# A change to a kernel

A Trainium2 kernel in raw Bass. Each change is traced through the code before it is run; then its result is given, and at the end why.

## The inputs

From the reference program:

~~~python
kernel_name = 'mk_flamingo_gated_d1_seqx_r4_6cda47'
~~~

The reference program's inputs, by name, type and shape:

~~~text
x: float32 [16, 256, 512]
ctx_2048: float32 [16, 256, 512]
g_xattn: float32 [1]
g_ffn: float32 [1]
L0_xattn_time_decay: float32 [512]
L0_xattn_time_first: float32 [512]
L0_ffn_gate_w: float32 [8, 512]
L0_ffn_wd: float32 [8, 128, 512]
L0_ffn_bd: float32 [8, 128]
L0_ffn_wu: float32 [8, 512, 128]
L0_ffn_bu: float32 [8, 512]
L0_ffn_ws_d: float32 [128, 512]
L0_ffn_bs_d: float32 [128]
L0_ffn_ws_u: float32 [512, 128]
L0_ffn_bs_u: float32 [512]
~~~

## The kernel

This version passes the check below.

~~~python
import numpy as np
import concourse.bass as bass
from concourse import mybir
from contextlib import ExitStack
B, T, C = 16, 256, 512
NE, BOT = 8, 128
P = 128
NH = NE + 1
GT = 512
SEQS = GT // T
NG = B * T // GT
NT = GT // P
NC = C // P
XS = 3
GATE = NC * NE
KB = 3 * NE + 3
SLOT = T + 1
EPS = 1e-5
O_ID = 0
O_BD = O_ID + P
O_TD = O_BD + NH
O_TF = O_TD + NC
O_GX = O_TF + NC
O_GF = O_GX + 1
O_IOTA = O_GF + 1
O_LOROW = O_IOTA + NE
O_HISIGN = O_LOROW + 1
O_SEL = O_HISIGN + 1
O_GW = O_SEL + NE
N_SMALL = O_GW + GATE
NW = NH * NC * BOT // C
RING = 4
def build(nc, x, ctx, smalls, bias_rows, w_down, w_up, out):
    F32, F32R, U32 = mybir.dt.float32, mybir.dt.float32r, mybir.dt.uint32
    ACT = mybir.ActivationFunctionType
    ALU = mybir.AluOpType
    x_d = x.rearrange("(g t p) c -> g t p c", t=NT, p=P)
    ctx_d = ctx.rearrange("(g t p) c -> g t p c", t=NT, p=P)
    out_d = out.rearrange("(g t p) c -> g t p c", t=NT, p=P)
    stack = ExitStack()
    with stack:
        def sb(name, shape, dt=F32):
            return stack.enter_context(nc.sbuf_tensor(name, shape, dt))
        def ps(name, shape):
            return stack.enter_context(nc.psum_tensor(name, shape, F32))
        def sem(name):
            return stack.enter_context(nc.semaphore(name))
        wd_hi = sb("wd_hi", [P, GATE + NH * NC * BOT], F32R)
        wd_lo = sb("wd_lo", [P, GATE + NH * NC * BOT], F32R)
        wu_hi = sb("wu_hi", [P, NH, C], F32R)
        wu_lo = sb("wu_lo", [P, NH, C], F32R)
        h_hi = sb("h_hi", [P, NH, GT], F32R)
        h_lo = sb("h_lo", [P, NH, GT], F32R)
        n_hi = sb("n_hi", [P, NC, GT], F32R)
        n_lo = sb("n_lo", [P, NC, GT], F32R)
        xs = sb("xs", [P, XS, NT, C])
        pk = sb("pk", [P, NT, C])
        cv = sb("cv", [P, NT, C])
        nd = sb("nd", [P, NC, 2, SEQS, SLOT])
        gl = sb("gl", [P, 2, GT])
        combT = sb("combT", [KB, GT], F32R)
        bias_r = sb("bias_r", [KB, C], F32R)
        sm = sb("sm", [P, N_SMALL])
        sel = sb("sel", [KB, NE], F32R)
        decay = sb("decay", [P, NC])
        s_old = sb("s_old", [P, NC])
        s_new = sb("s_new", [P, NC])
        tmp4 = sb("tmp4", [P, NC])
        tg = sb("tg", [P, 4])
        bn = sb("bn", [P, NT, 6])
        mv1 = sb("mv1", [P, NT, 2])
        ve1 = sb("ve1", [P, NT])
        rs1 = sb("rs1", [P, NT])
        nm1 = sb("nm1", [P, NT])
        bn2 = sb("bn2", [P, NT, 6])
        mv2 = sb("mv2", [P, NT, 2])
        ve2 = sb("ve2", [P, NT])
        rs2 = sb("rs2", [P, NT])
        nm2 = sb("nm2", [P, NT])
        mhalf = sb("mhalf", [P, NT])
        lg = sb("lg", [P, NT, NE])
        top = sb("top", [P, NT, 8])
        topi = sb("topi", [P, NT, 8], U32)
        gap = sb("gap", [P, NT])
        th = sb("th", [P, NT])
        wt = sb("wt", [P, 2, NT])
        oh = sb("oh", [P, 2, NT, NE])
        comb = sb("comb", [P, NT, KB], F32R)
        down_ps = ps("down_ps", [P, 2, GT])
        up_ps = ps("up_ps", [P, 2, C])
        work_ps = ps("work_ps", [P, 4, C])
        ident = sm[:, O_ID:O_ID + P]
        ident_k = sm[0:NE, O_ID:O_ID + NE]
        recip = cv
        bias_raw = xs[0:KB, 2, NT - 1, :]
        logit_sb = gl[0:NE, 1, :]
        def stage(n):
            return gl[:, 0, :] if n % RING == RING - 1 else xs[:, 2, n % RING, :]
        def down_at(i):
            return work_ps[:, 2, :] if i == NH - 1 else down_ps[:, i % 2, :]
        def normed(t):
            return nd[:, t, 1, :, 0:T]
        def normed_cols(t, c):
            s, at = c * P // T, c * P % T
            return nd[:, t, 1, s, at:at + P]
        def y_cols(c, t):
            s, at = t * P // T, t * P % T
            return nd[:, c, 0, s, at:at + P]
        def halves(ap):
            return ap.rearrange("p (s t) -> p s t", s=SEQS)
        small_in = sem("small_in")
        bias_in = sem("bias_in")
        w_in = [sem(f"w_in{n}") for n in range(RING)]
        x_in = [sem(f"x_in{t}") for t in range(NT)]
        ctx_in = [sem(f"ctx_in{t}") for t in range(NT)]
        slot_free = [sem(f"slot_free{t}") for t in range(NT)]
        w_hi = sem("w_hi")
        wd_split = sem("wd_split")
        wu_split = sem("wu_split")
        u_split = sem("u_split")
        tanh_done = sem("tanh_done")
        decay_step = sem("decay_step")
        scales_done = sem("scales_done")
        tg_done = sem("tg_done")
        const_step = sem("const_step")
        bn1_step = sem("bn1_step")
        ve1_done = sem("ve1_done")
        rs1_done = sem("rs1_done")
        nm1_done = sem("nm1_done")
        p_done = sem("p_done")
        pv_done = sem("pv_done")
        t_done = sem("t_done")
        sc_done = sem("sc_done")
        scan_done = sem("scan_done")
        nd_done = sem("nd_done")
        ln_done = sem("ln_done")
        r0_done = sem("r0_done")
        dr_done = sem("dr_done")
        r1_done = sem("r1_done")
        y_done = sem("y_done")
        yT_done = sem("yT_done")
        x1_done = sem("x1_done")
        bn2_step = sem("bn2_step")
        ve2_done = sem("ve2_done")
        rs2_done = sem("rs2_done")
        nm2_done = sem("nm2_done")
        hn_done = sem("hn_done")
        hT_done = sem("hT_done")
        n_hi_done = sem("n_hi_done")
        n_lo_done = sem("n_lo_done")
        logit_done = sem("logit_done")
        logit_out = sem("logit_out")
        lgT_done = sem("lgT_done")
        gate_step = sem("gate_step")
        th_done = sem("th_done")
        combT_ps = sem("combT_ps")
        combT_sb = sem("combT_sb")
        cb_done = sem("cb_done")
        down_done = sem("down_done")
        gelu_done = sem("gelu_done")
        mult_done = sem("mult_done")
        h_hi_done = sem("h_hi_done")
        h_lo_done = sem("h_lo_done")
        up_done = sem("up_done")
        fin_done = sem("fin_done")
        GS = 20
        CONSTS = 10
        block = stack.enter_context(nc.Block())
        def early(eng, value):
            if not isinstance(value, int):
                eng.compute_val(value)
            return value
        def over_groups(eng, body):
            with eng.Fori(0, NG // XS) as turn:
                for j in range(XS):
                    body(turn * XS + j, j, True, True)
            body(NG - 2, (NG - 2) % XS, True, False)
            body(NG - 1, (NG - 1) % XS, False, False)
        @block.sync
        def _(sp):
            def load_x(g, slot, t):
                sp.dma_start(xs[:, slot, t, :], x_d[g, t, :, :]).then_inc(x_in[t], 16)
            def load_ctx(g, t):
                sp.dma_start(cv[:, t, :], ctx_d[g, t, :, :]).then_inc(ctx_in[t], 16)
            def load_weights(n):
                if n >= RING:
                    m = n - RING
                    if m < NW:
                        sp.wait_ge(wd_split, m + 1)
                    else:
                        sp.wait_ge(wu_split, m - NW + 1)
                src = w_down[:, n * C:(n + 1) * C] if n < NW else w_up[:, (n - NW) * C:(n - NW + 1) * C]
                sp.dma_start(stage(n), src).then_inc(w_in[n % RING], 16)
            for t in range(NT):
                load_x(0, 0, t)
            sp.dma_start(sm[:, :], smalls).then_inc(small_in, 16)
            for t in range(NT):
                load_ctx(0, t)
            sp.dma_start(bias_raw, bias_rows).then_inc(bias_in, 16)
            for n in range(NW):
                load_weights(n)
            for t in range(NT):
                load_x(1, 1, t)
            for n in range(NW, 2 * NW):
                load_weights(n)
            for t in range(NT):
                sp.wait_ge(y_done, t + 1)
                load_ctx(1, t)
            sp.wait_ge(wu_split, NW)
            sp.wait_ge(const_step, CONSTS)
            for t in range(NT):
                sp.sem_inc(slot_free[t], 16)
            def body(g, slot, more, ahead):
                if ahead:
                    free, loaded = early(sp, g * 16 + 16), early(sp, g * 16 + 32)
                    for t in range(NT):
                        sp.wait_ge(slot_free[t], free)
                        sp.wait_ge(x_in[t], loaded)
                        load_x(g + 2, (slot + 2) % XS, t)
                    for t in range(NT):
                        sp.wait_ge(y_done, g * NC + NC + t + 1)
                        load_ctx(g + 2, t)
                for t in range(NT):
                    sp.wait_ge(fin_done, g * NT + t + 1)
                    sp.dma_start(out_d[g, t, :, :], xs[:, slot, t, :]).then_inc(slot_free[t], 16)
            over_groups(sp, body)
            for t in range(NT):
                sp.wait_ge(slot_free[t], NG * 16 + 16)
        @block.tensor
        def _(pe):
            def transpose_chunk(G, c, first=False):
                pe.wait_ge(p_done, G * NT + NT)
                pe.wait_ge(pv_done, G * NT + NT)
                if c < 2 and not first:
                    pe.wait_ge(n_hi_done, G * NC)
                    pe.wait_ge(n_lo_done, G * NC)
                    pe.wait_ge(gate_step, G * GS - GS + 5)
                if c >= 2:
                    pe.wait_ge(nd_done, G * NC + c - 1)
                pair = 2 * (c % 2)
                for s, src in enumerate((cv, pk)):
                    for t in range(NT):
                        last = nc.tensor.transpose(work_ps[:, pair + s, t * P:(t + 1) * P],
                                                   src[:, t, c * P:(c + 1) * P], ident)
                last.then_inc(t_done, 1)
            def transpose_y(G):
                pe.wait_ge(y_done, G * NC + NC)
                pe.wait_ge(gelu_done, G * NH)
                for t in range(NT):
                    for c in range(NC):
                        last = nc.tensor.transpose(work_ps[:, t, c * P:(c + 1) * P], y_cols(c, t), ident)
                    last.then_inc(yT_done, 1)
            def transpose_normed(G):
                pe.wait_ge(hn_done, G * NT + NT)
                for c in range(NC):
                    for t in range(NT):
                        last = nc.tensor.transpose(work_ps[:, c, t * P:(t + 1) * P], normed_cols(t, c), ident)
                    last.then_inc(hT_done, 1)
            def gate(G):
                pe.wait_ge(n_hi_done, G * NC + NC)
                pe.wait_ge(n_lo_done, G * NC + NC)
                k = 0
                for w, n in ((wd_hi, n_hi), (wd_hi, n_lo), (wd_lo, n_hi)):
                    for c in range(NC):
                        last = nc.tensor.matmul(work_ps[:, 3, :], w[:, c * NE:c * NE + P], n[:, c, :],
                                                start=(k == 0), stop=(k == 3 * NC - 1))
                        k += 1
                last.then_inc(logit_done, 1)
                copied = early(pe, G + 1)
                pe.wait_ge(small_in, 16)
                pe.wait_ge(logit_out, copied)
                for t in range(NT):
                    last = nc.tensor.transpose(work_ps[:, 3, t * NE:(t + 1) * NE],
                                               logit_sb[:, t * P:(t + 1) * P], ident_k)
                last.then_inc(lgT_done, 1)
            def down(g, i, more):
                if i == 0:
                    pe.wait_ge(n_hi_done, g * NC + NC)
                    pe.wait_ge(n_lo_done, g * NC + NC)
                if i == NH - 1:
                    if more:
                        pe.wait_ge(nd_done, g * NC + 2 * NC)
                elif i >= 2:
                    pe.wait_ge(gelu_done, g * NH + i - 1)
                k = 0
                for w, n in ((wd_hi, n_hi), (wd_hi, n_lo), (wd_lo, n_hi)):
                    for c in range(NC):
                        at = GATE + (i * NC + c) * BOT
                        last = nc.tensor.matmul(down_at(i), w[:, at:at + BOT], n[:, c, :],
                                                start=(k == 0), stop=(k == 3 * NC - 1))
                        k += 1
                last.then_inc(down_done, 1)
            def comb_transpose(g):
                pe.wait_ge(gate_step, g * GS + GS)
                for t in range(NT):
                    last = nc.tensor.transpose(up_ps[0:KB, 1, t * P:(t + 1) * P],
                                               comb[:, t, :].bitcast(F32), ident)
                last.then_inc(combT_ps, 1)
            def comb_spread(g, i):
                if i <= 2:
                    pe.wait_ge(combT_sb, g + 1)
                else:
                    pe.wait_ge(mult_done, g * NH + i - 1)
                nc.tensor.matmul(up_ps[:, (i + 1) % 2, :], sel[:, i - 1:i].to_broadcast([KB, P]), combT[:, :],
                                 start=True, stop=True).then_inc(cb_done, 1)
            def up(g, t, between=None):
                if t < 2:
                    pe.wait_ge(mult_done, g * NH + NH - 1 + t)
                else:
                    pe.wait_ge(fin_done, g * NT + t - 1)
                cols = slice(t * P, (t + 1) * P)
                nc.tensor.matmul(up_ps[:, t % 2, :], combT[:, cols], bias_r[:, :], start=True, stop=False)
                for i in range(NH):
                    if i == NH // 2 and between:
                        between()
                    if t == 0:
                        pe.wait_ge(h_hi_done, g * NH + i + 1)
                        pe.wait_ge(h_lo_done, g * NH + i + 1)
                    for k, (h, w) in enumerate(((h_hi, wu_hi), (h_hi, wu_lo), (h_lo, wu_hi))):
                        last = nc.tensor.matmul(up_ps[:, t % 2, :], h[:, i, cols], w[:, i, :],
                                                start=False, stop=(i == NH - 1 and k == 2))
                last.then_inc(up_done, 1)
            pe.wait_ge(small_in, 16)
            for c in range(NC):
                transpose_chunk(0, c, first=True)
            transpose_y(0)
            transpose_normed(0)
            pe.wait_ge(wd_split, NW)
            pe.wait_ge(const_step, CONSTS)
            gate(0)
            def body(g, slot, more, ahead):
                for i in range(NH):
                    down(g, i, more)
                    if more and i in (0, 1, 2, 4):
                        transpose_chunk(g + 1, (0, 1, 2, None, 3)[i])
                    if i == 0:
                        comb_transpose(g)
                    else:
                        comb_spread(g, i)
                up(g, 0)
                up(g, 1)
                up(g, 2, (lambda: transpose_y(g + 1)) if more else None)
                up(g, 3)
                if more:
                    transpose_normed(g + 1)
                    gate(g + 1)
            pe.wait_ge(wu_split, NW)
            over_groups(pe, body)
        @block.scalar
        def _(act):
            def exp_k(G, slot, t):
                act.wait_ge(nm1_done, G + 1)
                act.wait_ge(t_done, G * NC)
                nc.scalar.activation(pk[:, t, :], xs[:, slot, t, :], ACT.Exp, bias=nm1[:, t:t + 1],
                                     scale=rs1[:, t:t + 1]).then_inc(p_done, 1)
            def scan_copy(G, c):
                act.wait_ge(t_done, G * NC + c + 1)
                act.wait_ge(hT_done, G * NC)
                pair = 2 * (c % 2)
                nc.scalar.activation(nd[:, c, :, :, 1:SLOT],
                                     work_ps[:, pair:pair + 2, :].rearrange("p k (s t) -> p k s t", s=SEQS),
                                     ACT.Copy, scale=s_old[:, c:c + 1]).then_inc(sc_done, 1)
            def first_reciprocals(G):
                for c in range(NC):
                    act.wait_ge(nd_done, G * NC + c + 1)
                    act.wait_ge(t_done, G * NC + NC)
                    nc.scalar.activation(halves(recip[:, c, :]), nd[:, c, 1, :, 0:T], ACT.Ln).then_inc(ln_done, 1)
                for c in range(NC):
                    act.wait_ge(ln_done, G * NC + c + 1)
                    nc.scalar.activation(recip[:, c, :], recip[:, c, :], ACT.Exp, scale=-1.0).then_inc(r0_done, 1)
            def norm(G, slot, t):
                act.wait_ge(nm2_done, 2 * G + t // 2 + 1)
                act.wait_ge(y_done, G * NC + NC)
                nc.scalar.activation(normed(t), halves(xs[:, slot, t, :]), ACT.Identity, bias=nm2[:, t:t + 1],
                                     scale=rs2[:, t:t + 1]).then_inc(hn_done, 1)
            def norm_hi(G, c):
                act.wait_ge(hT_done, G * NC + c + 1)
                act.wait_ge(down_done, G * NH)
                nc.scalar.activation(n_hi[:, c, :], work_ps[:, c, :], ACT.Copy).then_inc(n_hi_done, 1)
            def gate_act(G):
                act.wait_ge(logit_done, G + 1)
                act.wait_ge(h_lo_done, G * NH)
                nc.scalar.activation(logit_sb, work_ps[0:NE, 3, :], ACT.Copy).then_inc(logit_out, 1)
                act.wait_ge(gate_step, G * GS + 6)
                nc.scalar.activation(th[:, :], gap[:, :], ACT.Tanh, scale=0.5).then_inc(th_done, 1)
            def comb_copy(g):
                act.wait_ge(combT_ps, g + 1)
                nc.scalar.activation(combT[:, :], up_ps[0:KB, 1, :], ACT.Copy).then_inc(combT_sb, 1)
            def gelu(g, i):
                act.wait_ge(down_done, g * NH + i + 1)
                if i == 1:
                    act.wait_ge(lgT_done, g + 1)
                if i >= 2:
                    act.wait_ge(h_lo_done, g * NH + i - 1)
                nc.scalar.activation(gl[:, i % 2, :], down_at(i), ACT.Gelu,
                                     bias=sm[:, O_BD + i:O_BD + i + 1]).then_inc(gelu_done, 1)
            def block_hi(g, i):
                act.wait_ge(mult_done, g * NH + i + 1)
                nc.scalar.activation(h_hi[:, i, :], gl[:, i % 2, :], ACT.Copy).then_inc(h_hi_done, 1)
            def weight_hi(n):
                act.wait_ge(w_in[n % RING], 16 * (n // RING + 1))
                dst = wd_hi[:, GATE + n * C:GATE + (n + 1) * C] if n < NW else wu_hi[:, n - NW, :]
                nc.scalar.activation(dst, stage(n), ACT.Copy).then_inc(w_hi, 1)
            def second_half(G, slot):
                for t in range(NT):
                    norm(G, slot, t)
                for c in range(NC):
                    norm_hi(G, c)
                gate_act(G)
            act.wait_ge(small_in, 16)
            nc.scalar.activation(th[:, 0:2], sm[:, O_GX:O_GX + 2], ACT.Tanh).then_inc(tanh_done, 1)
            nc.scalar.activation(tmp4[:, :], sm[:, O_TD:O_TD + NC], ACT.Exp).then_inc(decay_step, 1)
            act.wait_ge(decay_step, 1)
            nc.scalar.activation(decay[:, :], tmp4[:, :], ACT.Exp, scale=-1.0).then_inc(decay_step, 1)
            act.wait_ge(u_split, 2)
            nc.scalar.activation(s_old[:, :], s_old[:, :], ACT.Exp, scale=-1.0).then_inc(scales_done, 1)
            nc.scalar.activation(s_new[:, :], s_new[:, :], ACT.Exp).then_inc(scales_done, 1)
            for t in range(NT):
                exp_k(0, 0, t)
            act.wait_ge(scales_done, 2)
            for c in range(NC):
                scan_copy(0, c)
                weight_hi(c)
            first_reciprocals(0)
            for n in range(NC, NW):
                weight_hi(n)
            for t in range(NT):
                exp_k(1, 1, t)
            second_half(0, 0)
            for n in range(NW, 2 * NW):
                weight_hi(n)
            act.wait_ge(wu_split, NW)
            def body(g, slot, more, ahead):
                for i in range(6):
                    gelu(g, i)
                    if i == 0:
                        comb_copy(g)
                    else:
                        block_hi(g, i - 1)
                    if more and i in (1, 2, 3, 5):
                        scan_copy(g + 1, (None, 0, 1, 2, None, 3)[i])
                for i in range(6, NH):
                    gelu(g, i)
                    block_hi(g, i - 1)
                block_hi(g, NH - 1)
                if more:
                    first_reciprocals(g + 1)
                if ahead:
                    for t in range(NT):
                        exp_k(g + 2, (slot + 2) % XS, t)
                if more:
                    second_half(g + 1, (slot + 1) % XS)
            over_groups(act, body)
        @block.vector
        def _(dve):
            V = nc.vector
            def stats1(G, slot):
                for t in range(NT):
                    dve.wait_ge(x_in[t], G * 16 + 16)
                    V.bn_stats(bn[:, t, :], xs[:, slot, t, :]).then_inc(bn1_step, 1)
                measured = early(dve, G * 2 * NT + NT)
                dve.wait_ge(x_in[0], 16)
                dve.wait_ge(bn1_step, measured)
                for t in range(NT):
                    V.bn_aggr(mv1[:, t, :], bn[:, t, :]).then_inc(bn1_step, 1)
                dve.wait_ge(bn1_step, G * 2 * NT + 2 * NT)
                V.tensor_scalar(ve1[:, :], mv1[:, :, 1], EPS, None, ALU.add).then_inc(ve1_done, 1)
            def shift1(G):
                dve.wait_ge(rs1_done, G + 1)
                dve.wait_ge(p_done, G * NT)
                V.scalar_tensor_tensor(nm1[:, :], mv1[:, :, 0], -1.0, rs1[:, :], ALU.mult,
                                       ALU.mult).then_inc(nm1_done, 1)
            def scan(G, c):
                dve.wait_ge(sc_done, G * NC + c + 1)
                V.tensor_copy(nd[:, c, :, :, 0:1], nd[:, c, :, :, 1:2]).then_inc(scan_done, 1)
                dve.wait_ge(scan_done, G * 5 * NC + 5 * c + 1)
                for k in range(2):
                    for s in range(SEQS):
                        V.tensor_tensor_scan(nd[:, c, k, s, 1:SLOT], decay[:, c:c + 1].to_broadcast([P, T]),
                                             nd[:, c, k, s, 1:SLOT], 0.0, ALU.mult, ALU.add).then_inc(scan_done, 1)
                dve.wait_ge(scan_done, G * 5 * NC + 5 * (c + 1))
                pair = 2 * (c % 2)
                V.scalar_tensor_tensor(nd[:, c, :, :, 0:T],
                                       work_ps[:, pair:pair + 2, :].rearrange("p k (s t) -> p k s t", s=SEQS),
                                       s_new[:, c:c + 1], nd[:, c, :, :, 0:T], ALU.mult,
                                       ALU.add).then_inc(nd_done, 1)
            def quotient(G, c):
                dve.wait_ge(dr_done, G * NC + c + 1)
                V.scalar_tensor_tensor(halves(recip[:, c, :]), nd[:, c, 1, :, 0:T], 2.0, halves(recip[:, c, :]),
                                       ALU.subtract, ALU.mult).then_inc(r1_done, 1)
                dve.wait_ge(r1_done, G * NC + c + 1)
                V.tensor_tensor(nd[:, c, 0, :, 0:T], nd[:, c, 0, :, 0:T], halves(recip[:, c, :]),
                                ALU.mult).then_inc(y_done, 1)
            def residual(G, slot, t):
                dve.wait_ge(yT_done, G * NT + t + 1)
                V.scalar_tensor_tensor(xs[:, slot, t, :], work_ps[:, t, :], tg[:, 0:1], xs[:, slot, t, :],
                                       ALU.mult, ALU.add).then_inc(x1_done, 1)
                dve.wait_ge(x1_done, G * NT + t + 1)
                V.bn_stats(bn2[:, t, :], xs[:, slot, t, :]).then_inc(bn2_step, 1)
            def stats2(G, pair):
                measured = early(dve, G * 2 * NT + 4 * pair + 2)
                dve.wait_ge(x_in[0], 16)
                dve.wait_ge(bn2_step, measured)
                for t in (2 * pair, 2 * pair + 1):
                    V.bn_aggr(mv2[:, t, :], bn2[:, t, :]).then_inc(bn2_step, 1)
                dve.wait_ge(bn2_step, G * 2 * NT + 4 * pair + 4)
                at = slice(2 * pair, 2 * pair + 2)
                V.tensor_scalar(ve2[:, at], mv2[:, at, 1], EPS, None, ALU.add).then_inc(ve2_done, 1)
            def shift2(G, pair):
                dve.wait_ge(rs2_done, 2 * G + pair + 1)
                dve.wait_ge(hn_done, G * NT)
                at = slice(2 * pair, 2 * pair + 2)
                V.scalar_tensor_tensor(nm2[:, at], mv2[:, at, 0], -1.0, rs2[:, at], ALU.mult,
                                       ALU.mult).then_inc(nm2_done, 1)
            def norm_lo(G, c):
                dve.wait_ge(n_hi_done, G * NC + c + 1)
                V.tensor_tensor(n_lo[:, c, :], work_ps[:, c, :], n_hi[:, c, :].bitcast(F32),
                                ALU.subtract).then_inc(n_lo_done, 1)
            def routing(G):
                base = G * GS
                dve.wait_ge(lgT_done, G + 1)
                V.tensor_copy(lg[:, :, :], work_ps[:, 3, 0:NT * NE].rearrange("p (t e) -> p t e", t=NT)) \
                    .then_inc(gate_step, 1)
                for t in range(NT):
                    V.max(top[:, t, :], work_ps[:, 3, t * NE:(t + 1) * NE]).then_inc(gate_step, 1)
                dve.wait_ge(gate_step, base + 5)
                V.tensor_tensor(gap[:, :], top[:, :, 0], top[:, :, 1], ALU.subtract).then_inc(gate_step, 1)
                for t in range(NT):
                    V.max_index(topi[:, t, :], top[:, t, :], lg[:, t, :]).then_inc(gate_step, 1)
                dve.wait_ge(gate_step, base + 10)
                for k in range(2):
                    V.tensor_tensor(oh[:, k, :, :],
                                    sm[:, O_IOTA:O_IOTA + NE].unsqueeze(1).to_broadcast([P, NT, NE]),
                                    topi[:, :, k:k + 1].to_broadcast([P, NT, NE]), ALU.is_equal) \
                        .then_inc(gate_step, 1)
                dve.wait_ge(th_done, G + 1)
                V.tensor_scalar(wt[:, 0, :], th[:, :], tg[:, 2:3], tg[:, 2:3], ALU.mult, ALU.add) \
                    .then_inc(gate_step, 1)
                V.tensor_scalar(wt[:, 1, :], th[:, :], tg[:, 3:4], tg[:, 2:3], ALU.mult, ALU.add) \
                    .then_inc(gate_step, 1)
                dve.wait_ge(gate_step, base + 14)
                for k in range(2):
                    V.tensor_tensor(oh[:, k, :, :], oh[:, k, :, :],
                                    wt[:, k, :].unsqueeze(2).to_broadcast([P, NT, NE]), ALU.mult) \
                        .then_inc(gate_step, 1)
                dve.wait_ge(gate_step, base + 16)
                V.tensor_tensor(lg[:, :, :], oh[:, 0, :, :], oh[:, 1, :, :], ALU.add).then_inc(gate_step, 1)
                dve.wait_ge(gate_step, base + 17)
                dve.wait_ge(combT_ps, G)
                V.tensor_copy(comb[:, :, 0:NE], lg[:, :, :]).then_inc(gate_step, 1)
                V.tensor_copy(comb[:, :, 2 * NE:3 * NE], lg[:, :, :]).then_inc(gate_step, 1)
                dve.wait_ge(gate_step, base + 18)
                V.tensor_tensor(comb[:, :, NE:2 * NE], lg[:, :, :], comb[:, :, 0:NE].bitcast(F32),
                                ALU.subtract).then_inc(gate_step, 1)
            def mult(g, i):
                dve.wait_ge(gelu_done, g * NH + i + 1)
                if i == 0:
                    V.tensor_scalar(gl[:, 0, :], gl[:, 0, :], tg[:, 1:2], None, ALU.mult).then_inc(mult_done, 1)
                else:
                    dve.wait_ge(cb_done, g * NE + i)
                    V.tensor_tensor(gl[:, i % 2, :], up_ps[:, (i + 1) % 2, :], gl[:, i % 2, :],
                                    ALU.mult).then_inc(mult_done, 1)
            def finish(g, slot, t):
                dve.wait_ge(up_done, g * NT + t + 1)
                V.tensor_tensor(xs[:, slot, t, :], up_ps[:, t % 2, :], xs[:, slot, t, :],
                                ALU.add).then_inc(fin_done, 1)
            V.memset(mhalf[:, :], -0.5).then_inc(const_step, 1)
            stats1(0, 0)
            dve.wait_ge(small_in, 16)
            V.tensor_scalar(s_old[:, :], sm[:, O_TF:O_TF + NC], 0.0, None, ALU.max).then_inc(u_split, 1)
            V.tensor_scalar(s_new[:, :], sm[:, O_TF:O_TF + NC], 0.0, None, ALU.min).then_inc(u_split, 1)
            shift1(0)
            dve.wait_ge(tanh_done, 1)
            for k, (col, f) in enumerate(((0, -1.0), (1, 1.0), (1, 0.5), (1, -0.5))):
                V.tensor_scalar(tg[:, k:k + 1], th[:, col:col + 1], f, None, ALU.mult).then_inc(tg_done, 1)
            dve.wait_ge(tg_done, 4)
            for col in (3 * NE, 3 * NE + 2):
                V.tensor_copy(comb[:, :, col], tg[:, 1:2].to_broadcast([P, NT])).then_inc(const_step, 1)
            dve.wait_ge(const_step, 3)
            V.tensor_tensor(comb[:, :, 3 * NE + 1], tg[:, 1:2].to_broadcast([P, NT]),
                            comb[:, :, 3 * NE].bitcast(F32), ALU.subtract).then_inc(const_step, 1)
            V.tensor_copy(sel[:, :], sm[0:KB, O_SEL:O_SEL + NE]).then_inc(const_step, 1)
            V.tensor_copy(wd_hi[:, 0:GATE], sm[:, O_GW:O_GW + GATE]).then_inc(const_step, 1)
            dve.wait_ge(const_step, 6)
            V.tensor_tensor(wd_lo[:, 0:GATE], sm[:, O_GW:O_GW + GATE], wd_hi[:, 0:GATE].bitcast(F32),
                            ALU.subtract).then_inc(const_step, 1)
            dve.wait_ge(decay_step, 2)
            dve.wait_ge(scales_done, 2)
            for c in range(NC):
                scan(0, c)
            dve.wait_ge(bias_in, 16)
            V.tensor_copy(bias_r[:, :], bias_raw).then_inc(const_step, 1)
            dve.wait_ge(const_step, 8)
            V.tensor_scalar(bias_raw, bias_raw, sm[0:KB, O_LOROW:O_LOROW + 1], None, ALU.mult) \
                .then_inc(const_step, 1)
            dve.wait_ge(const_step, 9)
            V.scalar_tensor_tensor(bias_r[:, :], bias_r[:, :].bitcast(F32), sm[0:KB, O_HISIGN:O_HISIGN + 1],
                                   bias_raw, ALU.mult, ALU.add).then_inc(const_step, 1)
            for c in range(NC):
                quotient(0, c)
            stats1(1, 1)
            shift1(1)
            for pair in range(2):
                residual(0, 0, 2 * pair)
                residual(0, 0, 2 * pair + 1)
                stats2(0, pair)
            shift2(0, 0)
            shift2(0, 1)
            for c in range(NC):
                norm_lo(0, c)
            routing(0)
            for n in range(NW):
                dve.wait_ge(w_hi, NW + n + 1)
                V.tensor_tensor(wu_lo[:, n, :], stage(NW + n), wu_hi[:, n, :].bitcast(F32),
                                ALU.subtract).then_inc(wu_split, 1)
            def body(g, slot, more, ahead):
                G, slot1 = g + 1, (slot + 1) % XS
                mult(g, 0)
                if more:
                    scan(G, 0)
                mult(g, 1)
                if more:
                    scan(G, 1)
                mult(g, 2)
                if more:
                    scan(G, 2)
                mult(g, 3)
                if ahead:
                    stats1(g + 2, (slot + 2) % XS)
                mult(g, 4)
                if more:
                    scan(G, 3)
                mult(g, 5)
                if ahead:
                    shift1(g + 2)
                mult(g, 6)
                mult(g, 7)
                mult(g, 8)
                finish(g, slot, 0)
                if more:
                    for c in range(NC):
                        quotient(G, c)
                finish(g, slot, 1)
                if more:
                    residual(G, slot1, 0)
                    residual(G, slot1, 1)
                    stats2(G, 0)
                    residual(G, slot1, 2)
                    shift2(G, 0)
                    residual(G, slot1, 3)
                    stats2(G, 1)
                    shift2(G, 1)
                finish(g, slot, 2)
                if more:
                    for c in range(NC):
                        norm_lo(G, c)
                finish(g, slot, 3)
                if more:
                    routing(G)
            over_groups(dve, body)
        @block.gpsimd
        def _(pool):
            Q = nc.gpsimd
            def rstd1(G):
                pool.wait_ge(ve1_done, G + 1)
                pool.wait_ge(p_done, G * NT)
                Q.tensor_tensor(rs1[:, :], ve1[:, :], mhalf[:, :], ALU.pow).then_inc(rs1_done, 1)
            def rstd2(G, pair):
                pool.wait_ge(ve2_done, 2 * G + pair + 1)
                pool.wait_ge(hn_done, G * NT)
                at = slice(2 * pair, 2 * pair + 2)
                Q.tensor_tensor(rs2[:, at], ve2[:, at], mhalf[:, at], ALU.pow).then_inc(rs2_done, 1)
            def weigh_ctx(G, t):
                pool.wait_ge(p_done, G * NT + t + 1)
                pool.wait_ge(ctx_in[t], G * 16 + 16)
                Q.tensor_tensor(cv[:, t, :], cv[:, t, :], pk[:, t, :], ALU.mult).then_inc(pv_done, 1)
            def den_times_recip(G, c):
                pool.wait_ge(r0_done, G * NC + c + 1)
                Q.tensor_tensor(nd[:, c, 1, :, 0:T], nd[:, c, 1, :, 0:T], halves(recip[:, c, :]),
                                ALU.mult).then_inc(dr_done, 1)
            def block_lo(g, i):
                pool.wait_ge(h_hi_done, g * NH + i + 1)
                Q.tensor_tensor(h_lo[:, i, :], gl[:, i % 2, :], h_hi[:, i, :].bitcast(F32),
                                ALU.subtract).then_inc(h_lo_done, 1)
            def weight_lo(n):
                pool.wait_ge(w_hi, n + 1)
                at = slice(GATE + n * C, GATE + (n + 1) * C)
                Q.tensor_tensor(wd_lo[:, at], stage(n), wd_hi[:, at].bitcast(F32), ALU.subtract).then_inc(wd_split, 1)
            pool.wait_ge(const_step, 1)
            rstd1(0)
            for t in range(NT):
                weigh_ctx(0, t)
            for n in range(4):
                weight_lo(n)
            for c in range(NC):
                den_times_recip(0, c)
            for n in range(4, NW):
                weight_lo(n)
            rstd1(1)
            rstd2(0, 0)
            rstd2(0, 1)
            for t in range(NT):
                weigh_ctx(1, t)
            def body(g, slot, more, ahead):
                for i in range(NH):
                    block_lo(g, i)
                    if i == 4 and ahead:
                        rstd1(g + 2)
                if more:
                    for c in range(NC):
                        den_times_recip(g + 1, c)
                if more:
                    if ahead:
                        weigh_ctx(g + 2, 0)
                        weigh_ctx(g + 2, 1)
                    rstd2(g + 1, 0)
                    rstd2(g + 1, 1)
                    if ahead:
                        weigh_ctx(g + 2, 2)
                        weigh_ctx(g + 2, 3)
            over_groups(pool, body)
def kernel(x, ctx_2048, g_xattn, g_ffn, L0_xattn_time_decay, L0_xattn_time_first, L0_ffn_gate_w, L0_ffn_wd,
           L0_ffn_bd, L0_ffn_wu, L0_ffn_bu, L0_ffn_ws_d, L0_ffn_bs_d, L0_ffn_ws_u, L0_ffn_bs_u):
    import concourse.bacc as bacc
    from concourse.bass_utils import run_bass_kernel_spmd
    def a(v):
        return np.asarray(v)
    wd_all = np.concatenate([a(L0_ffn_ws_d)[None], a(L0_ffn_wd)])
    w_down = np.ascontiguousarray(wd_all.reshape(NH, BOT, NC, P).transpose(3, 0, 2, 1).reshape(P, NH * NC * BOT))
    wu_all = np.concatenate([a(L0_ffn_ws_u)[None], a(L0_ffn_wu)])
    w_up = np.ascontiguousarray(wu_all.transpose(2, 0, 1).reshape(P, NH * C))
    smalls = np.zeros((P, N_SMALL), np.float32)
    smalls[:, O_ID:O_ID + P] = np.eye(P, dtype=np.float32)
    smalls[:, O_BD:O_BD + NH] = np.concatenate([a(L0_ffn_bs_d)[None], a(L0_ffn_bd)]).T
    smalls[:, O_TD:O_TD + NC] = a(L0_xattn_time_decay).reshape(NC, P).T
    smalls[:, O_TF:O_TF + NC] = a(L0_xattn_time_first).reshape(NC, P).T
    smalls[:, O_GX:O_GX + 1] = a(g_xattn)
    smalls[:, O_GF:O_GF + 1] = a(g_ffn)
    smalls[:, O_IOTA:O_IOTA + NE] = np.arange(NE, dtype=np.float32)
    low = list(range(2 * NE, 3 * NE)) + [3 * NE + 2]
    smalls[low, O_LOROW] = 1.0
    smalls[:, O_HISIGN] = 1.0
    smalls[low, O_HISIGN] = -1.0
    for e in range(NE):
        smalls[[e, NE + e], O_SEL + e] = 1.0
    smalls[:, O_GW:O_GW + GATE] = a(L0_ffn_gate_w).reshape(NE, NC, P).transpose(2, 1, 0).reshape(P, GATE)
    bu, bs = a(L0_ffn_bu), a(L0_ffn_bs_u)[None]
    bias_rows = np.concatenate([bu, bu, bu, bs, bs, bs])
    nc = bacc.Bacc("TRN2", target_bir_lowering=False, num_devices=1)
    arrays = {"x": a(x).reshape(B * T, C), "ctx": a(ctx_2048).reshape(B * T, C), "smalls": smalls,
              "bias_rows": bias_rows, "w_down": w_down, "w_up": w_up}
    aps = [nc.dram_tensor(name, v.shape, mybir.dt.from_np(v.dtype), kind="ExternalInput").ap()
           for name, v in arrays.items()]
    out = nc.dram_tensor("out", (B * T, C), mybir.dt.float32, kind="ExternalOutput").ap()
    build(nc, *aps, out)
    r = run_bass_kernel_spmd(nc, [arrays], core_ids=[0])
    return r.results[0]["out"].reshape(B, T, C)
~~~

## The check

Each version is built for the chip and then run in the instruction-level simulator with its race detector on. The run must end, and the outputs must be finite and agree with the reference within bounds. A version can fail by a data race, a semaphore race, a deadlock, NaN or inf, wrong values, a read of memory that it has not written, or a refusal by the build. The simulator fills memory that was never written with NaN and refuses most reads of bytes that still belong to an earlier tile.

## Change 1, to the kernel above

~~~diff
--- before.py
+++ after.py
@@ -232,8 +232,8 @@
                 pe.wait_ge(p_done, G * NT + NT)
                 pe.wait_ge(pv_done, G * NT + NT)
                 if c < 2 and not first:
-                    pe.wait_ge(n_hi_done, G * NC)
-                    pe.wait_ge(n_lo_done, G * NC)
+                    pe.wait_ge(n_hi_done, G * NT)
+                    pe.wait_ge(n_lo_done, G * NT)
                     pe.wait_ge(gate_step, G * GS - GS + 5)
                 if c >= 2:
                     pe.wait_ge(nd_done, G * NC + c - 1)
@@ -250,15 +250,15 @@
                     for c in range(NC):
                         last = nc.tensor.transpose(work_ps[:, t, c * P:(c + 1) * P], y_cols(c, t), ident)
                     last.then_inc(yT_done, 1)
-            def transpose_normed(G):
-                pe.wait_ge(hn_done, G * NT + NT)
-                for c in range(NC):
-                    for t in range(NT):
-                        last = nc.tensor.transpose(work_ps[:, c, t * P:(t + 1) * P], normed_cols(t, c), ident)
+            def transpose_normed(G, pair):
+                for t in (2 * pair, 2 * pair + 1):
+                    pe.wait_ge(hn_done, G * NT + t + 1)
+                    for c in range(NC):
+                        last = nc.tensor.transpose(work_ps[:, t, c * P:(c + 1) * P], normed_cols(t, c), ident)
                     last.then_inc(hT_done, 1)
             def gate(G):
-                pe.wait_ge(n_hi_done, G * NC + NC)
-                pe.wait_ge(n_lo_done, G * NC + NC)
+                pe.wait_ge(n_hi_done, G * NT + NT)
+                pe.wait_ge(n_lo_done, G * NT + NT)
                 k = 0
                 for w, n in ((wd_hi, n_hi), (wd_hi, n_lo), (wd_lo, n_hi)):
                     for c in range(NC):
@@ -266,6 +266,7 @@
                                                 start=(k == 0), stop=(k == 3 * NC - 1))
                         k += 1
                 last.then_inc(logit_done, 1)
+            def transpose_logits(G):
                 copied = early(pe, G + 1)
                 pe.wait_ge(small_in, 16)
                 pe.wait_ge(logit_out, copied)
@@ -273,10 +274,10 @@
                     last = nc.tensor.transpose(work_ps[:, 3, t * NE:(t + 1) * NE],
                                                logit_sb[:, t * P:(t + 1) * P], ident_k)
                 last.then_inc(lgT_done, 1)
-            def down(g, i, more):
+            def down(g, i, more, between=None):
                 if i == 0:
-                    pe.wait_ge(n_hi_done, g * NC + NC)
-                    pe.wait_ge(n_lo_done, g * NC + NC)
+                    pe.wait_ge(n_hi_done, g * NT + NT)
+                    pe.wait_ge(n_lo_done, g * NT + NT)
                 if i == NH - 1:
                     if more:
                         pe.wait_ge(nd_done, g * NC + 2 * NC)
@@ -285,6 +286,8 @@
                 k = 0
                 for w, n in ((wd_hi, n_hi), (wd_hi, n_lo), (wd_lo, n_hi)):
                     for c in range(NC):
+                        if k == 3 * NC // 2 and between:
+                            between()
                         at = GATE + (i * NC + c) * BOT
                         last = nc.tensor.matmul(down_at(i), w[:, at:at + BOT], n[:, c, :],
                                                 start=(k == 0), stop=(k == 3 * NC - 1))
@@ -303,7 +306,7 @@
                     pe.wait_ge(mult_done, g * NH + i - 1)
                 nc.tensor.matmul(up_ps[:, (i + 1) % 2, :], sel[:, i - 1:i].to_broadcast([KB, P]), combT[:, :],
                                  start=True, stop=True).then_inc(cb_done, 1)
-            def up(g, t, between=None):
+            def up(g, t, between={}):
                 if t < 2:
                     pe.wait_ge(mult_done, g * NH + NH - 1 + t)
                 else:
@@ -311,8 +314,8 @@
                 cols = slice(t * P, (t + 1) * P)
                 nc.tensor.matmul(up_ps[:, t % 2, :], combT[:, cols], bias_r[:, :], start=True, stop=False)
                 for i in range(NH):
-                    if i == NH // 2 and between:
-                        between()
+                    if i in between:
+                        between[i]()
                     if t == 0:
                         pe.wait_ge(h_hi_done, g * NH + i + 1)
                         pe.wait_ge(h_lo_done, g * NH + i + 1)
@@ -324,26 +327,31 @@
             for c in range(NC):
                 transpose_chunk(0, c, first=True)
             transpose_y(0)
-            transpose_normed(0)
+            transpose_normed(0, 0)
+            transpose_normed(0, 1)
             pe.wait_ge(wd_split, NW)
             pe.wait_ge(const_step, CONSTS)
             gate(0)
             def body(g, slot, more, ahead):
-                for i in range(NH):
+                down(g, 0, more, lambda: transpose_logits(g))
+                if more:
+                    transpose_chunk(g + 1, 0)
+                down(g, 1, more, lambda: comb_transpose(g))
+                comb_spread(g, 1)
+                for i in range(2, NH):
+                    if more and i in (2, 3, 5):
+                        transpose_chunk(g + 1, {2: 1, 3: 2, 5: 3}[i])
                     down(g, i, more)
-                    if more and i in (0, 1, 2, 4):
-                        transpose_chunk(g + 1, (0, 1, 2, None, 3)[i])
-                    if i == 0:
-                        comb_transpose(g)
-                    else:
-                        comb_spread(g, i)
+                    comb_spread(g, i)
                 up(g, 0)
                 up(g, 1)
-                up(g, 2, (lambda: transpose_y(g + 1)) if more else None)
-                up(g, 3)
-                if more:
-                    transpose_normed(g + 1)
+                if more:
+                    up(g, 2, {4: lambda: transpose_y(g + 1)})
+                    up(g, 3, {4: lambda: transpose_normed(g + 1, 0), 8: lambda: transpose_normed(g + 1, 1)})
                     gate(g + 1)
+                else:
+                    up(g, 2)
+                    up(g, 3)
             pe.wait_ge(wu_split, NW)
             over_groups(pe, body)
         @block.scalar
@@ -355,7 +363,7 @@
                                      scale=rs1[:, t:t + 1]).then_inc(p_done, 1)
             def scan_copy(G, c):
                 act.wait_ge(t_done, G * NC + c + 1)
-                act.wait_ge(hT_done, G * NC)
+                act.wait_ge(hT_done, G * NT)
                 pair = 2 * (c % 2)
                 nc.scalar.activation(nd[:, c, :, :, 1:SLOT],
                                      work_ps[:, pair:pair + 2, :].rearrange("p k (s t) -> p k s t", s=SEQS),
@@ -373,13 +381,13 @@
                 act.wait_ge(y_done, G * NC + NC)
                 nc.scalar.activation(normed(t), halves(xs[:, slot, t, :]), ACT.Identity, bias=nm2[:, t:t + 1],
                                      scale=rs2[:, t:t + 1]).then_inc(hn_done, 1)
-            def norm_hi(G, c):
-                act.wait_ge(hT_done, G * NC + c + 1)
+            def norm_hi(G, t):
+                act.wait_ge(hT_done, G * NT + t + 1)
                 act.wait_ge(down_done, G * NH)
-                nc.scalar.activation(n_hi[:, c, :], work_ps[:, c, :], ACT.Copy).then_inc(n_hi_done, 1)
+                cols = slice(t * P, (t + 1) * P)
+                nc.scalar.activation(n_hi[:, :, cols], work_ps[:, t, :].rearrange("p (c n) -> p c n", c=NC), ACT.Copy).then_inc(n_hi_done, 1)
             def gate_act(G):
                 act.wait_ge(logit_done, G + 1)
-                act.wait_ge(h_lo_done, G * NH)
                 nc.scalar.activation(logit_sb, work_ps[0:NE, 3, :], ACT.Copy).then_inc(logit_out, 1)
                 act.wait_ge(gate_step, G * GS + 6)
                 nc.scalar.activation(th[:, :], gap[:, :], ACT.Tanh, scale=0.5).then_inc(th_done, 1)
@@ -404,9 +412,8 @@
             def second_half(G, slot):
                 for t in range(NT):
                     norm(G, slot, t)
-                for c in range(NC):
-                    norm_hi(G, c)
-                gate_act(G)
+                for t in range(NT):
+                    norm_hi(G, t)
             act.wait_ge(small_in, 16)
             nc.scalar.activation(th[:, 0:2], sm[:, O_GX:O_GX + 2], ACT.Tanh).then_inc(tanh_done, 1)
             nc.scalar.activation(tmp4[:, :], sm[:, O_TD:O_TD + NC], ACT.Exp).then_inc(decay_step, 1)
@@ -431,16 +438,15 @@
                 weight_hi(n)
             act.wait_ge(wu_split, NW)
             def body(g, slot, more, ahead):
-                for i in range(6):
+                gate_act(g)
+                gelu(g, 0)
+                if more:
+                    scan_copy(g + 1, 0)
+                comb_copy(g)
+                for i in range(1, NH):
                     gelu(g, i)
-                    if i == 0:
-                        comb_copy(g)
-                    else:
-                        block_hi(g, i - 1)
-                    if more and i in (1, 2, 3, 5):
-                        scan_copy(g + 1, (None, 0, 1, 2, None, 3)[i])
-                for i in range(6, NH):
-                    gelu(g, i)
+                    if more and i in (1, 2, 4):
+                        scan_copy(g + 1, {1: 1, 2: 2, 4: 3}[i])
                     block_hi(g, i - 1)
                 block_hi(g, NH - 1)
                 if more:
@@ -491,13 +497,15 @@
                 dve.wait_ge(r1_done, G * NC + c + 1)
                 V.tensor_tensor(nd[:, c, 0, :, 0:T], nd[:, c, 0, :, 0:T], halves(recip[:, c, :]),
                                 ALU.mult).then_inc(y_done, 1)
-            def residual(G, slot, t):
-                dve.wait_ge(yT_done, G * NT + t + 1)
-                V.scalar_tensor_tensor(xs[:, slot, t, :], work_ps[:, t, :], tg[:, 0:1], xs[:, slot, t, :],
-                                       ALU.mult, ALU.add).then_inc(x1_done, 1)
-                dve.wait_ge(x1_done, G * NT + t + 1)
-                V.bn_stats(bn2[:, t, :], xs[:, slot, t, :]).then_inc(bn2_step, 1)
-            def stats2(G, pair):
+            def residual(G, slot, pair):
+                for t in (2 * pair, 2 * pair + 1):
+                    dve.wait_ge(yT_done, G * NT + t + 1)
+                    V.scalar_tensor_tensor(xs[:, slot, t, :], work_ps[:, t, :], tg[:, 0:1], xs[:, slot, t, :],
+                                           ALU.mult, ALU.add).then_inc(x1_done, 1)
+            def stats2(G, slot, pair):
+                for t in (2 * pair, 2 * pair + 1):
+                    dve.wait_ge(x1_done, G * NT + t + 1)
+                    V.bn_stats(bn2[:, t, :], xs[:, slot, t, :]).then_inc(bn2_step, 1)
                 measured = early(dve, G * 2 * NT + 4 * pair + 2)
                 dve.wait_ge(x_in[0], 16)
                 dve.wait_ge(bn2_step, measured)
@@ -512,9 +520,10 @@
                 at = slice(2 * pair, 2 * pair + 2)
                 V.scalar_tensor_tensor(nm2[:, at], mv2[:, at, 0], -1.0, rs2[:, at], ALU.mult,
                                        ALU.mult).then_inc(nm2_done, 1)
-            def norm_lo(G, c):
-                dve.wait_ge(n_hi_done, G * NC + c + 1)
-                V.tensor_tensor(n_lo[:, c, :], work_ps[:, c, :], n_hi[:, c, :].bitcast(F32),
+            def norm_lo(G, t):
+                dve.wait_ge(n_hi_done, G * NT + t + 1)
+                cols = slice(t * P, (t + 1) * P)
+                V.tensor_tensor(n_lo[:, :, cols], work_ps[:, t, :].rearrange("p (c n) -> p c n", c=NC), n_hi[:, :, cols].bitcast(F32),
                                 ALU.subtract).then_inc(n_lo_done, 1)
             def routing(G):
                 base = G * GS
@@ -600,63 +609,47 @@
                 quotient(0, c)
             stats1(1, 1)
             shift1(1)
-            for pair in range(2):
-                residual(0, 0, 2 * pair)
-                residual(0, 0, 2 * pair + 1)
-                stats2(0, pair)
+            residual(0, 0, 0)
+            stats2(0, 0, 0)
+            residual(0, 0, 1)
             shift2(0, 0)
+            stats2(0, 0, 1)
             shift2(0, 1)
-            for c in range(NC):
-                norm_lo(0, c)
-            routing(0)
+            for t in range(NT):
+                norm_lo(0, t)
             for n in range(NW):
                 dve.wait_ge(w_hi, NW + n + 1)
                 V.tensor_tensor(wu_lo[:, n, :], stage(NW + n), wu_hi[:, n, :].bitcast(F32),
                                 ALU.subtract).then_inc(wu_split, 1)
             def body(g, slot, more, ahead):
                 G, slot1 = g + 1, (slot + 1) % XS
+                routing(g)
                 mult(g, 0)
-                if more:
-                    scan(G, 0)
-                mult(g, 1)
-                if more:
-                    scan(G, 1)
-                mult(g, 2)
-                if more:
-                    scan(G, 2)
-                mult(g, 3)
-                if ahead:
-                    stats1(g + 2, (slot + 2) % XS)
-                mult(g, 4)
-                if more:
-                    scan(G, 3)
-                mult(g, 5)
-                if ahead:
-                    shift1(g + 2)
-                mult(g, 6)
-                mult(g, 7)
-                mult(g, 8)
+                for i in range(1, NH):
+                    if more and i in (1, 2, 3, 5):
+                        scan(G, {1: 0, 2: 1, 3: 2, 5: 3}[i])
+                    mult(g, i)
+                    if ahead and i == 3:
+                        stats1(g + 2, (slot + 2) % XS)
+                    if ahead and i == 5:
+                        shift1(g + 2)
                 finish(g, slot, 0)
                 if more:
                     for c in range(NC):
                         quotient(G, c)
+                    residual(G, slot1, 0)
                 finish(g, slot, 1)
                 if more:
-                    residual(G, slot1, 0)
+                    stats2(G, slot1, 0)
                     residual(G, slot1, 1)
-                    stats2(G, 0)
-                    residual(G, slot1, 2)
                     shift2(G, 0)
-                    residual(G, slot1, 3)
-                    stats2(G, 1)
+                    stats2(G, slot1, 1)
                     shift2(G, 1)
                 finish(g, slot, 2)
                 if more:
-                    for c in range(NC):
-                        norm_lo(G, c)
+                    for t in range(NT):
+                        norm_lo(G, t)
                 finish(g, slot, 3)
-                if more:
-                    routing(G)
             over_groups(dve, body)
         @block.gpsimd
         def _(pool):
~~~

### Trace

1. Hunks in order.
 - transpose_chunk: n_hi_done/n_lo_done thresholds G*NC become G*NT.
 - transpose_normed: now per pair; writes work_ps bank t, increments hT_done per t.
 - gate: logit transposes split off as transpose_logits (logit_out, lgT_done, bank 3).
 - down and up: `between` hooks.
 - PE prologue and body: transpose_logits inside down 0, comb_transpose inside down 1, chunks 1, 2, 3 before downs 2, 3, 5, transpose_normed inside up 3.
 - ACT: norm_hi per t; gate_act loses `h_lo_done` and opens the body; scan copies move after gelus 0, 1, 2, 4.
 - DVE: residual and stats2 regrouped by pair, norm_lo per t, routing(g) opens the body.

2. Counts. NT = C/P = GT/P = 4 = NC, so the renamed thresholds keep their values. hT_done, n_hi_done and n_lo_done still rise by 4 a group. For G=1, t=2, norm_hi waits hT_done >= 7, the third increment of that group. All come from one engine in order.

3. Layout. `work_ps[:, t, c * P:(c + 1) * P]` takes the transpose of normed_cols(t, c), i.e. channels c by tokens t. norm_hi views the bank as "p (c n) -> p c n" with n=128 and stores to n_hi[:, :, cols], shape [128, 4, 128] on both sides. norm_lo uses the same views. So n_hi[:, c, t*128:...] is what gate and down read. DVE has one PSUM input and one SBUF input, which the Trainium skill's PSUM page allows (at most one tensor input from PSUM).

4. May transpose_normed pair 0 overwrite bank 0 or 1 while residual still reads it? PE waits `hn_done, G * NT + t + 1`. norm(t) waits nm2_done 2G + t//2 + 1, from shift2 of the pair, which follows stats2's waits on x1_done for both tiles. Bank 0 and 1 reads have therefore finished. Residual of pair 1 reads banks 2 and 3, and those are other banks. Pair 1 needs nm2_done 2G+2, after its own residuals.

5. Bank 3 chain. gate(G) waits n_hi_done and n_lo_done G*4+4, so norm_hi and norm_lo of t=3 have read bank 3. gate_act reads after logit_done; transpose_logits writes after logit_out; routing reads after lgT_done. Chunk 1 of g+1 writes banks 2 and 3 after `gate_step, G * GS - GS + 5` with G=g+1, i.e. g*20+5: the copy and four max reads. Separated.

6. Removed wait: gate_act writes logit_sb = gl[0:8, 1, :], and Pool's block_lo(g-1, 7) reads gl[:, 1, :]. What orders them now? logit_done comes from gate(g), queued on PE after up(g-1, 0), which waits `h_lo_done, g * NH + i + 1` for every i, up to all nine of group g-1. ACT inherits that through logit_done. The same chain protects gelu(g, 0)'s write of gl[:, 0, :] against block_lo(g-1, 8). For g=0, gl[:, 1] has no earlier user, and the staging use of gl[:, 0] is closed by `act.wait_ge(wu_split, NW)`. gelu(g, 1) still waits lgT_done before replacing the logits.

7. Start of a body, run for g=0. PE is in down 0 and at k=6 waits logit_out 1. ACT's gate_act(0) needs only logit_done 1, already given in the prologue, then waits gate_step 6. DVE routing(0) waits lgT_done 1, which PE gives mid down 0, and delivers step 6; ACT gives th_done; DVE runs to 20. PE finishes down 0, then chunk 0 (gate_step 5), then down 1 up to comb_transpose, waiting step 20. ACT takes gelu 0, scan_copy 0 (chunk 0 precedes down 1), comb_copy. comb_spread 1 then has combT_sb. No circle. With routing(0) moved after the wu_lo loop, do weights wait on it? weight_hi(NW..) on ACT no longer sits behind gate_act, and wu_split depends only on w_hi.

8. Middle of the body. PE: chunk 1, down 2 (gelu 0), spread 2; chunk 2 waits nd_done of scan 0; down 3 (gelu 1), spread 3 (mults 0, 1); down 4 (gelu 2), spread 4 (mult 2); chunk 3 waits scan 1. ACT: gelu 1, scan_copy 1 (chunk 1 precedes down 2), block_hi 0 (mult 0); gelu 2, scan_copy 2, block_hi 1; gelu 3, block_hi 2; gelu 4, scan_copy 3. DVE: scan 0 before mult 1, scan 1 before mult 2, scan 2 before mult 3, scan 3 before mult 5. scan 2 needs scan_copy 2, which needs chunk 2, which needs scan 0. scan 3 needs chunk 3, needing spread 4 (mult 2) and scan 1. Every dependency points backwards. stats1(g+2) waits x loads gated on the output of g-1, whose finishes precede this body.

9. Does an inserted transpose disturb an open accumulation? transpose_logits goes to work_ps bank 3 while down 0 accumulates in down_ps bank 0; comb_transpose goes to up_ps bank 1 while down 1 uses down_ps bank 1; transpose_normed goes to work_ps while up 3 uses up_ps bank 1. The Trainium skill confines a first_mm clear to the output's 2 KiB bank, so the sums survive.

10. up_ps bank 1 before comb_transpose: last reader finish(g-1, 3) precedes routing(g) on DVE's strict FIFO, and gate_step 20 follows it. comb_spread 1 writes bank 0, read last by finish(g-1, 2). comb_spread 2 writes bank 1 after combT_sb.

11. Tail. DVE: finish 0, quotients, residual pair 0 (needs transpose_y inside up 2; up 2 needs only finish 0), finish 1, stats2, residual pair 1, shifts. up 3 starts after finish 1. Its transposes need hn_done, from shift2, rstd2 and norm; neither shift waits for up 3. finish 2 needs up 2 only, norm_lo follows, finish 3 needs up 3, and gate needs norm_lo. Pool's weigh_ctx ahead of rstd2 needs exp_k(g+2), whose t_done was given by chunk 3, and ctx loads gated by y_done. That clears.

12. bn2_step: stats2 pair 0 adds two stats then two aggr, 4; pair 1 reaches 8. The waits G*8+2, +4, +6, +8 match. x1_done waits come after their own increments are queued.

13. nd reuse: scan_copy(g+1) waits hT_done (g+1)*4, all normed transposes of g. norm_hi waits down_done G*9 before replacing n_hi. On the last group (g=7, more false) down 8 writes bank 2, read before n_lo_done 32, which down 0 awaited. The hooks there are only the two inside downs 0 and 1, neither needing g+1.

14. Weighing: no fault was found. The riskiest new access is gate_act's write of gl[:, 1, :] without its h_lo_done wait, closed by `pe.wait_ge(h_lo_done, g * NH + i + 1)` in up(g, 0) ahead of logit_done. A pass is expected.

Verdict before the run: it passes the check (chance of passing: 90 in 100).

### Result

The version passed the check.

## Why change 1 passed

A near version failed with a data race:

~~~text
PsumBankConflict: PSUM bank conflict (core 0): Activation READ(work_ps) and the earlier PE WRITE(work_ps) both use PSUM bank 4, partitions 0-31, and nothing orders them: the earlier instruction is PE instruction #53 and engine Activation is only synchronized with PE instructions through #52.
Prior Instruction I-455 :  PE Matmult wait:S[hn_done]>=2 out=[dt.float32@work_ps_set+128:[[2048, 128], [1, 128]]] in=[dt.float32@sm_set:[[197, 128], [1, 128]], dt.float32@nd_set+1542:[[4112, 128], [1, 128]]] start_tensor_calc=True stop_tensor_calc=True is_transpose=True tile_size=(128, 128) tile_position=(0, 0) 
[cut]
~~~

From that version to this one:

~~~diff
--- before.py
+++ after.py
@@ -252,9 +252,8 @@
                     last.then_inc(yT_done, 1)
             def transpose_normed(G, pair):
-                pe.wait_ge(x1_done, G * NT + NT)
                 for t in (2 * pair, 2 * pair + 1):
                     pe.wait_ge(hn_done, G * NT + t + 1)
                     for c in range(NC):
-                        last = nc.tensor.transpose(work_ps[:, c, t * P:(t + 1) * P], normed_cols(t, c), ident)
+                        last = nc.tensor.transpose(work_ps[:, t, c * P:(c + 1) * P], normed_cols(t, c), ident)
                     last.then_inc(hT_done, 1)
             def gate(G):
@@ -387,5 +386,5 @@
                 act.wait_ge(down_done, G * NH)
                 cols = slice(t * P, (t + 1) * P)
-                nc.scalar.activation(n_hi[:, :, cols], work_ps[:, :, cols], ACT.Copy).then_inc(n_hi_done, 1)
+                nc.scalar.activation(n_hi[:, :, cols], work_ps[:, t, :].rearrange("p (c n) -> p c n", c=NC), ACT.Copy).then_inc(n_hi_done, 1)
             def gate_act(G):
                 act.wait_ge(logit_done, G + 1)
@@ -525,5 +524,5 @@
                 dve.wait_ge(n_hi_done, G * NT + t + 1)
                 cols = slice(t * P, (t + 1) * P)
-                V.tensor_tensor(n_lo[:, :, cols], work_ps[:, :, cols], n_hi[:, :, cols].bitcast(F32),
+                V.tensor_tensor(n_lo[:, :, cols], work_ps[:, t, :].rearrange("p (c n) -> p c n", c=NC), n_hi[:, :, cols].bitcast(F32),
                                 ALU.subtract).then_inc(n_lo_done, 1)
             def routing(G):
~~~

The easiest place to break was the per-tile handover from PE to ACT. norm_hi(t) starts at `act.wait_ge(hT_done, G * NT + t + 1)`, while PE may already be transposing tile t+1.

The line that keeps it right is `work_ps[:, t, c * P:(c + 1) * P]`. All four transposes of tile t fill bank t, and the next tile goes to another bank. norm_hi and norm_lo read the same `work_ps[:, t, :]`.

The near version wrote `work_ps[:, c, t * P:(t + 1) * P]`, so every tile touched all four banks. Its ACT read `work_ps[:, :, cols]` after hT_done covered tile 0 only. The message's write fits t=1, c=0: it waits hn_done>=2, and its output is at +128. Forty-eight earlier transposes plus four for tile 0 make 52, and the conflict is with #53. The reader is likely norm_hi(0, 0); its columns are disjoint, but the bank is shared. The message gives the ordering fault. The Trainium skill's PSUM page gives the rule: two engines must be kept apart by bank and quadrant, not by address.

The near version's `x1_done` wait also went. Pair 0 now writes banks 0 and 1 only, whose residual reads precede nm2_done, and pair 1 follows its own residuals.

The trace in hindsight. The forecast was right. Steps 2 to 4 decided it: four increments a group, one bank per tile, and residual reads ordered through x1_done and nm2_done. They supply the facts for the main risk, but no step asks outright whether ACT reads tile t while PE writes tile t+1, the pair behind the near version's message. Step 14 named the removed `h_lo_done` wait as riskiest instead; step 6 closes it correctly, through up(g-1, 0) ahead of gate(g). The pass settles in the simulator the doubts on hang, race and values in steps 5 to 13. Nothing was run on a chip.

To carry over. When a semaphore handover is made finer, from a whole block to one tile, check that each unit handed over has its own PSUM bank; disjoint columns of one bank do not keep the writing and reading engines apart.
